# A change to a kernel

A Trainium2 kernel in raw Bass. Each change is traced through the code before it is run; then its result is given, and at the end why.

## The inputs

The reference program's inputs, by name, type and shape:

~~~text
x: float32 [32, 128, 128]
fside_Bx8_0: float32 [32, 8]
condB_sharedgateprob: float32 [32]
itok_B_0_15: int32 [32]
itok_B_0_63: int32 [32]
itok_B_0_2: int32 [32]
L0_cond_Wg: float32 [8, 128, 512]
L0_cond_Wu: float32 [8, 128, 512]
L0_cond_Wd: float32 [8, 512, 128]
L0_cond_Sg: float32 [128, 512]
L0_cond_Su: float32 [128, 512]
L0_cond_Sd: float32 [512, 128]
L1_cond_fc1_w: float32 [512, 128]
L1_cond_fc1_b: float32 [512]
L1_cond_fc2_w: float32 [96, 512]
L1_cond_fc2_b: float32 [96]
L1_cond_experts_w: float32 [16, 32, 512]
L1_cond_experts_b: float32 [16, 32]
L2_cond_W: float32 [64, 128, 128]
L2_cond_b: float32 [64, 128]
L3_cond_Wi0: float32 [5, 128, 512]
L3_cond_Wi1: float32 [5, 128, 512]
L3_cond_Wo: float32 [5, 512, 128]
L3_cond_sWi0: float32 [128, 512]
L3_cond_sWi1: float32 [128, 512]
L3_cond_sWo: float32 [512, 128]
L3_cond_g0: float32 [256, 128]
L3_cond_g1: float32 [128, 2]
~~~

## The kernel

This version passes the check below. Parts that the changes do not touch are left out, as marked.

~~~python
from contextlib import ExitStack
import concourse.bass as bass
from concourse import mybir
F32 = mybir.dt.float32
F32R = mybir.dt.float32r
I32 = mybir.dt.int32
ALU = mybir.AluOpType
ACT = mybir.ActivationFunctionType
P = 128
B = 32
GB = 4
GT = GB * P
NG = B // GB
NPAIR = NG // 2
FC = 4
F = FC * P
# ... lines 17 to 20 left out
SHARED = P - PART
E2 = 64
E3 = 5
WSET = 3 * F
# ... lines 25 to 27 left out
SET_AT = [2 * WSET, 0]
RING_AT = 4 * WSET
EXP_AT = 2 * WSET
EXP_STEP = 4 * F
RBUF = RING_AT + 2 * FC * 2 * GT
LAST_RING = (NPAIR - 1) % 2 * 2
GATE_STEPS = 12
def reach(eng, sem, value):
    if isinstance(value, int) and value <= 0:
        return
    eng.wait_ge(sem, value)
def build_kernel(nc, x, fside, sgate, idx1, idx2, idx3, Wg, Wu, Wd, Sg, Su, Sd,
                 fc1_w, fc1_b, fc2_w, fc2_b, ex_w, ex_b, W2, b2,
                 Wi0, Wi1, Wo, sWi0, sWi1, sWo, g0, g1, out):
    with ExitStack() as ctx:
# ... lines 43 to 46 left out
        def sem(name):
            return ctx.enter_context(nc.semaphore(name))
        psG = [bank("psG0"), bank("psG1")]
        psU = [bank("psU0"), bank("psU1")]
        psY = [bank("psY0"), bank("psY1")]
        psX = [bank("psX0"), bank("psX1")]
        xT = sb("xT", [P, B * P])
        xhi = sb("xhi", [P, B * P], F32R)
        xlo = sb("xlo", [P, B * P], F32R)
# ... lines 56 to 58 left out
        hid = sb("hid", [P, 4, GT])
        h1 = sb("h1", [P, 2, FC, GT])
        ident = sb("ident", [P, P])
# ... lines 62 to 76 left out
        g1b = sb("g1b", [P, 2, P])
        g0s = sb("g0s", [P, 2, P])
# ... lines 79 to 88 left out
        gE = sb("gE", [P, 2 * GB])
        gS = sb("gS", [P, 2 * GB])
        ghid = sb("ghid", [P, 2 * GB])
        glog = sb("glog", [P, 2, 2 * GB])
# ... lines 93 to 100 left out
        gw = sb("gw", [P, 2, 2 * GB])
        h1f = h1[:, :, :, :].rearrange("p a c n -> p (a c n)")
        xtok = h1f.rearrange("p (b d) -> p b d", b=B)
        hT = h1f[:, 0:2 * F].rearrange("p (a n) -> p a n", a=2)
        esb = h1f[:, 2 * F:6 * F].rearrange("p (a j n) -> p a j n", a=2 * 2, j=GB)
        osb = h1f[:, 6 * F:8 * F].rearrange("p (a j n) -> p a j n", a=2, j=GB)
        w2f = w2[:, :, :, :, :].rearrange("p a j c n -> p (a j c n)")
        z = w2f[:, 0:2 * GT].rearrange("p (a j n) -> p a j n", a=2, j=GB)
        part = z
        last_e = w2f[:, 6 * GT:8 * GT].rearrange("p (a j n) -> p a j n", a=2, j=GB)
        ssb = w2f[:, 2 * GT:6 * GT].rearrange("p (a j n) -> p a j n", a=2 * 2, j=GB)
# ... lines 112 to 114 left out
        def wset(par, lo, q, c):
            at = SET_AT[par] + lo * WSET + q * F + c * P
            return rbuf[:, at:at + P]
        def shid(c, lo):
            return (xlo if lo else xhi)[:, c * GT:(c + 1) * GT]
# ... lines 120 to 125 stand in the diff
        raw_in = [sem("raw_in0"), sem("raw_in1")]
        cat_in = [sem("cat_in0"), sem("cat_in1")]
        wo_in, e0_in, out_sem = sem("wo_in"), sem("e0_in"), [sem("out_sem0"), sem("out_sem1")]
        ident_ok, hot_ok = sem("ident_ok"), sem("hot_ok")
        xt_ready, xt_done, xhi_done, xlo_done = sem("xt_ready"), sem("xt_done"), sem("xhi_done"), sem("xlo_done")
        sg_hi, gates_ok, g1b_ok = sem("sg_hi"), sem("gates_ok"), sem("g1b_ok")
        tr_ready, tr_done, fc1hi_ok, fc1lo_ok, fc2_ok = (sem("tr_ready"), sem("tr_done"), sem("fc1hi_ok"),
                                                         sem("fc1lo_ok"), sem("fc2_ok"))
        bias_ready, bias_ok = sem("bias_ready"), sem("bias_ok")
        whi_done, wlo_done = sem("whi_done"), sem("wlo_done")
        g_ready, u_ready, d_done = sem("g_ready"), sem("u_ready"), sem("d_done")
        silu_done, mul_done, hi_done, lo_done, y_added = (sem("silu_done"), sem("mul_done"), sem("hi_done"),
                                                          sem("lo_done"), sem("y_added"))
        fc_ready, gelu_done, l1_ready, l2_ready = sem("fc_ready"), sem("gelu_done"), sem("l1_ready"), sem("l2_ready")
        x1hi, x1lo, x2_done, x3_done, w2_ready = (sem("x1hi"), sem("x1lo"), sem("x2_done"), sem("x3_done"),
                                                  sem("w2_ready"))
        p_in, last_in = [sem("p_in0"), sem("p_in1")], sem("last_in")
        phi_done, plo_done = sem("phi_done"), sem("plo_done")
        xshi, xslo = sem("xshi"), sem("xslo")
# ... lines 145 to 151 stand in the diff
        @block.sync
        def _(sp):
            def load_raw(par, gate, up, down, free):
                if free is not None:
                    sp.wait_ge(wlo_done, free)
                for q, w in ((0, gate), (1, up)):
                    sp.dma_start(raw[:, par, q * F:(q + 1) * F], w).then_inc(raw_in[par], 16)
                sp.dma_start(raw[:, par, 2 * F:3 * F].rearrange("p (c d) -> p c d", c=FC),
                             down.rearrange("(c p) d -> p c d", p=P)).then_inc(raw_in[par], 16)
# ... lines 161 to 167 stand in the diff
            sp.dma_start(raw[:, 0, 2 * F:3 * F].rearrange("p (c d) -> p c d", c=FC),
                         Sd.rearrange("(c p) d -> p c d", p=P)).then_inc(first_in[2], 16)
            load_x(2)
            sp.dma_start(gates[:, 0:B], sgate.partition_broadcast(P)).then_inc(small_in, 16)
            sp.dma_start(fs[:, :], fside.rearrange("b e -> (b e)").partition_broadcast(P)).then_inc(small_in, 16)
            for g in range(3, NG):
                load_x(g)
# ... lines 175 to 187 left out
            sp.dma_start(g0s[:, :, :], g0.rearrange("(a p) d -> p a d", p=P)).then_inc(g_in, 16)
# ... lines 189 to 191 left out
            with sp.Fori(1, NPAIR) as p:
# ... lines 193 to 207 left out
            def load_piece(half, e, free):
# ... lines 209 to 211 left out
                src = w[e] if isinstance(e, int) else w[bass.ds(e, 1)].rearrange("a d f -> (a d) f")
                sp.dma_start(raw[:, half, 0:F], src).then_inc(p_in[half], 16)
            sp.wait_ge(idx_in, 48)
            for half in range(2):
                for j in range(GB):
                    load_cat(bass.ds(half * GB + j, 1), half, j)
# ... lines 218 to 222 left out
            def load_cats(p, half):
                sp.wait_ge(l2_ready, 2 * p + half - 1)
                for j in range(GB):
                    load_cat(bass.ds(8 * p + (half * GB + j), 1), half, j)
            for half in range(2):
                load_piece(half, 1, half + 3)
            with sp.Fori(1, NPAIR - 1) as p:
                for half in range(2):
                    load_cats(p, half)
# ... lines 232 to 255 stand in the diff
            pool.wait_ge(ident_ok, 1)
            pool.affine_select(out=ident[:, :], in_=ident[:, :], compare_op=ALU.not_equal, fill=1.0, base=0,
                               pattern=[[-1, P]], channel_multiplier=1).then_inc(ident_ok, 1)
            pool.iota(row_id[:, :], pattern=[[0, 1]], base=0, channel_multiplier=1).then_inc(hot_ok, 1)
# ... lines 260 to 264 left out
            def expert_columns(b, half, j, free):
# ... lines 266 to 268 left out
                pool.tensor_copy(w2[:, half, j, :, SHARED:P],
                                 exT[:, bass.ds(n, 1), :, :].rearrange("p a c n -> p (a c) n")).then_inc(w2_ready, 1)
            for s in range(2 * GB):
                expert_columns(bass.ds(s, 1), s // GB, s % GB, None)
            with pool.Fori(1, NPAIR) as p:
                for s in range(2 * GB):
# ... lines 275 to 282 stand in the diff
                sc.activation(rbuf[:, SET_AT[0] + q * F:SET_AT[0] + (q + 1) * F], raw[:, 0, q * F:(q + 1) * F],
                              ACT.Copy).then_inc(whi_done, 1)
            def slot(p, s, hi=True, gu=True):
                T, c = 64 * p + s, s % FC
                if gu:
                    sc.wait_ge(g_ready, T + 1)
                    reach(sc, mul_done, T - 1)
                    sc.activation(act[:, c % 2, :], psG[c % 2][:, :], ACT.Silu).then_inc(silu_done, 1)
                if hi:
                    sc.wait_ge(mul_done, T)
                    reach(sc, d_done, T - 8)
                    k = (s - 1) % FC
                    sc.activation(ring((s - 1) // FC % 2, k, 0), hid[:, k, :], ACT.Copy).then_inc(hi_done, 1)
            def split_third(p, r, third):
                par = (r + 1) % 2
                sc.wait_ge(raw_in[par], 48 * p + 48 * ((r + 1 + par) // 2))
                reach(sc, d_done, 64 * p + TILES * r)
                at = SET_AT[par] + third * F
                sc.activation(rbuf[:, at:at + F], raw[:, par, third * F:(third + 1) * F], ACT.Copy) \
                    .then_inc(whi_done, 1)
            def round_(p, r):
                for t in range(TILES):
                    s = TILES * r + t
                    slot(p, s, hi=s > 0)
                    if r == 0 and t - 1 in X_TILE:
                        x_hi(X_TILE.index(t - 1) + 1)
                    if t % 8 == 1 and t > 8:
# ... lines 310 to 316 stand in the diff
            sc.wait_ge(tr_done, 6)
            sc.activation(fc1hi[:, :], fc1T[:, :], ACT.Copy).then_inc(fc1hi_ok, 1)
            with sc.Fori(0, NE // 2) as p:
                for r in (1, 2):
                    round_(p, r)
            def split_x1(g):
                sc.wait_ge(y_added, 4 * g + (TL0 - TILES + 4))
                sc.wait_ge(u_ready, 4 * g + (TL0 - TILES + 4))
                sc.activation(xhi[:, bass.ds(g * GT, GT)], xT[:, bass.ds(g * GT, GT)], ACT.Copy).then_inc(x1hi, 1)
            def l1_slot(g, half, e, last_expert=False):
                for c in range(FC):
                    sc.wait_ge(fc_ready, 4 * g + (c + 1))
                    if c == 0:
                        reach(sc, l1_ready, 4 * g - 4)
                    sc.activation(h1[:, half, c, :], psG[c % 2][:, :], ACT.Gelu, bias=fc1b[:, c:c + 1]) \
                        .then_inc(gelu_done, 1)
                    if c == (3 if isinstance(g, int) and g == 0 else 1):
                        sc.wait_ge(p_in[half], 16 * e + 16)
                        sc.wait_ge(d_done, TL0)
                        at = EXP_AT + half * 2 * F
                        sc.activation(rbuf[:, bass.ds(e * EXP_STEP + at, F)], raw[:, half, 0:F], ACT.Copy) \
                            .then_inc(phi_done, 1)
                    if c == 3 and (not isinstance(g, int) or g + 2 < NG):
                        split_x1(g + 2)
                if last_expert:
                    for w in range(2):
                        sc.wait_ge(last_in, 32)
                        at = EXP_AT + (E3 - 1) * EXP_STEP + w * 2 * F
                        sc.activation(rbuf[:, at:at + F], raw[:, w, F:2 * F], ACT.Copy).then_inc(phi_done, 1)
# ... lines 346 to 354 left out
            def split_x3(g, half):
                sc.wait_ge(x3_done, 4 * g + 4)
                reach(sc, u3, 8 * g - 8)
                sc.activation(xs_hi[:, half, :], xT[:, bass.ds(g * GT, GT)], ACT.Copy).then_inc(xshi, 1)
# ... lines 359 to 361 left out
            def l3_slot(g, half, first=False, last=False, stream=True, mix=None):
                for k in range(8):
                    K = 8 * g + k
                    if stream:
                        sc.wait_ge(g3, K + 1)
                        reach(sc, mul3, K - 1)
                        sc.activation(act[:, k % 2, :], psG[k % 2][:, :], ACT.Gelu_apprx_tanh).then_inc(gelu3, 1)
                        if k % 2 == 1:
                            q = 4 * g + (k - 1) // 2
                            sc.wait_ge(mul3, K)
                            reach(sc, d_done, q - 3 + TL0)
                            sc.activation(shid((k - 1) // 2, 0), hid[:, (k - 1) % 4, :], ACT.Copy).then_inc(shi, 1)
                    if k % 2 == 0 and (not first or k >= 4) and (stream or k < 4):
                        r = 4 * g + (k // 2 - 2)
                        sc.wait_ge(t_ready, r + 1)
                        reach(sc, e_done, r - 1)
                        sc.activation(hT[:, (k // 2) % 2, :], psX[0][:, :], ACT.Copy).then_inc(t_out, 1)
                    if k == 1 and mix is not None:
                        gate_tanh(mix)
                    if k == 1 and not first:
                        sc.wait_ge(d_done, 4 * g + TL0)
                        sc.activation(ssb[:, bass.ds((g + 3) % 4, 1), :, :].rearrange("p a j n -> p (a j n)"),
                                      psY[0][:, :], ACT.Copy) \
                            .then_inc(s_out, 1)
                    if k == 4 and not first:
                        sc.wait_ge(e_done, 4 * g)
                        sc.activation(esb[:, bass.ds((g + 3) % 4, 1), :, :].rearrange("p a j n -> p (a j n)"),
                                      psY[1][:, :], ACT.Copy) \
                            .then_inc(e_out, 1)
                    if k == 2 and not last and stream:
                        split_x3(g + 1, 1 - half)
            def gate_tanh(p):
                sc.wait_ge(gate_dve, GATE_STEPS * p + 6)
                sc.activation(gtanh[:, :, :], gdiff[:, :, :], ACT.Tanh, scale=0.5).then_inc(gate_act, 1)
            l3_slot(0, 0, first=True)
            l3_slot(1, 1)
            with sc.Fori(1, NPAIR - 1) as p:
                l3_slot(2 * p, 0)
                l3_slot(2 * p + 1, 1, mix=p - 1)
# ... lines 401 to 406 stand in the diff
                sc.activation(last_e[:, n // GB, n % GB, :], esb[:, LAST_RING + n // GB, n % GB, :], ACT.Identity,
                              scale=gw[:, 0, n:n + 1]).then_inc(last_scaled, 1)
        @block.vector
# ... lines 410 to 421 stand in the diff
                ve.wait_ge(*((whi_done, q) if q else (sg_hi, 1)))
                ve.wait_ge(first_in[q], 16)
                split_lo(rbuf[:, SET_AT[0] + WSET + q * F:SET_AT[0] + WSET + (q + 1) * F],
                         raw[:, 0, q * F:(q + 1) * F], rbuf[:, SET_AT[0] + q * F:SET_AT[0] + (q + 1) * F], wlo_done)
            def weigh():
                ve.wait_ge(small_in, 32)
                ve.tensor_scalar(omg[:, :], gates[:, 0:B], -1.0, 1.0, ALU.mult, ALU.add).then_inc(gates_ok, 1)
                ve.wait_ge(gates_ok, 1)
                ve.tensor_tensor(gates[:, B:ROUNDS * B].rearrange("p (e b) -> p e b", e=NE),
                                 fs[:, :].rearrange("p (b e) -> p e b", e=NE),
                                 omg[:, :].unsqueeze(1).to_broadcast([P, NE, B]), ALU.mult).then_inc(gates_ok, 1)
            def add_piece(p, s):
                T, c = 64 * p + s, s % FC
                ve.wait_ge(d_done, T - (8 - FC) - c)
                xb = xT[:, (s - 8) % B * P:((s - 8) % B + 1) * P]
                ve.scalar_tensor_tensor(out=xb, in0=psY[s // FC % 2][:, c * P:(c + 1) * P],
                                        scalar=gates[:, bass.ds(T - 8, 1)], in1=xb,
                                        op0=ALU.mult, op1=ALU.add).then_inc(y_added, 1)
            def lo_part(p, s):
# ... lines 441 to 443 left out
                reach(ve, d_done, T - 8)
                split_lo(ring(half, k, 1), hid[:, k, :], ring(half, k, 0), lo_done)
            def slot(p, s, head=False):
# ... lines 447 to 450 left out
                ve.tensor_tensor(hid[:, c, :], act[:, c % 2, :], psU[c % 2][:, :], ALU.mult).then_inc(mul_done, 1)
# ... lines 452 to 455 left out
            def third_lo(p, r, third):
                par = (r + 1) % 2
                ve.wait_ge(whi_done, 6 * p + (3 * (r + 1) + third))
                at = SET_AT[par] + third * F
                split_lo(rbuf[:, at + WSET:at + WSET + F], raw[:, par, third * F:(third + 1) * F],
                         rbuf[:, at:at + F], wlo_done)
            def l1_weights(i):
                ve.wait_ge(tr_ready, i + 1)
                if i < 4:
                    dst = exT[:, 4 * i:4 * i + 4, :, :].rearrange("p e c n -> p c e n")
                    src = psX[i % 2][:, :].rearrange("p (c e n) -> p c e n", c=FC, e=4)
                elif i == 4:
                    dst = w2[:, 0, 0, :, 0:SHARED]
                    src = psX[0][:, 0:FC * SHARED].rearrange("p (c n) -> p c n", c=FC)
                else:
                    dst, src = fc1T[:, :], psX[1][:, :]
                ve.tensor_copy(dst, src).then_inc(tr_done, 1)
# ... lines 473 to 479 left out
            def round_(p, r):
                for t in range(TILES):
                    s = TILES * r + t
                    slot(p, s, head=r == 0)
                    if r == 0:
                        if t == 0:
                            first_lo(2)
                        if t in X_TILE:
                            x_out(X_TILE.index(t) + 1)
                        if t - 2 in X_TILE:
                            x_lo(X_TILE.index(t - 2) + 1)
                        if t == 4:
                            weigh()
                        if t == 22:
                            one_hot()
                        if t - 1 in L1W_TILE:
# ... lines 496 to 506 stand in the diff
            ve.tensor_copy(bias1[:, :], psX[0][:, 0:B]).then_inc(bias_ok, 1)
            ve.tensor_copy(bias2[:, :], psX[1][:, 0:B]).then_inc(bias_ok, 1)
            for a in range(2):
                ve.tensor_copy(g1b[:, a, :], g1s[:, a:a + 1].to_broadcast([P, P])).then_inc(g1b_ok, 1)
            ve.wait_ge(fc1hi_ok, 1)
            split_lo(fc1lo[:, :], fc1T[:, :], fc1hi[:, :], fc1lo_ok)
# ... lines 513 to 515 left out
            def x1_lo(g):
                ve.wait_ge(x1hi, g + 1)
                split_lo(xlo[:, bass.ds(g * GT, GT)], xT[:, bass.ds(g * GT, GT)], xhi[:, bass.ds(g * GT, GT)], x1lo)
            def residual(g, src, bias, done):
                for j in range(GB):
                    xb = xT[:, bass.ds(g * GT + j * P, P)]
                    ve.scalar_tensor_tensor(out=xb, in0=src[:, j * P:(j + 1) * P],
                                            scalar=bias[:, bass.ds(4 * g + j, 1)], in1=xb,
                                            op0=ALU.add, op1=ALU.add).then_inc(done, 1)
            def x3_lo(g, half):
                ve.wait_ge(xshi, g + 1)
                split_lo(xs_lo[:, half, :], xT[:, bass.ds(g * GT, GT)], xs_hi[:, half, :], xslo)
            def add_l1(g):
                ve.wait_ge(l1_ready, 4 * g + 4)
                residual(g, psY[g % 2], bias1, x2_done)
# ... lines 531 to 533 left out
            def piece_lo(e, half, at_raw, count):
                ve.wait_ge(phi_done, count)
                at = EXP_AT + half * 2 * F
                split_lo(rbuf[:, e * EXP_STEP + (at + F):e * EXP_STEP + (at + 2 * F)], raw[:, half, at_raw:at_raw + F],
                         rbuf[:, e * EXP_STEP + at:e * EXP_STEP + (at + F)], plo_done)
            def l1_slot(g, half, e):
                if g >= 3:
                    add_l2(g - 3)
                if g + 2 < NG:
# ... lines 543 to 547 left out
                if g == NG - 1:
# ... lines 549 to 554 left out
            for at in range(8):
                add_piece(0, TL0 + at)
            ve.wait_ge(bias_ok, 2)
            ve.wait_ge(y_added, TL0)
            for g in range(NG):
                l1_slot(g, g % 2, g // 2)
            def gate_columns(p):
                ve.wait_ge(s_out, 2 * p + 2)
# ... lines 563 to 581 stand in the diff
                ve.wait_ge(gate_dve, GATE_STEPS * p + 5)
                ve.tensor_tensor(gdiff[:, :, :], glog[:, :, :], gmax[:, :].unsqueeze(1).to_broadcast([P, 2, 2 * GB]),
                                 ALU.subtract).then_inc(gate_dve, 1)
            def gate_weights(p):
                both = [P, 2, 2 * GB]
                ve.wait_ge(gate_act, p + 1)
                ve.tensor_scalar(gnum[:, :, :], gtanh[:, :, :], 1.0, None, ALU.add).then_inc(gate_dve, 1)
                ve.tensor_scalar(gden[:, :, :], gtanh[:, :, :], -1.0, 1.0, ALU.mult, ALU.add).then_inc(gate_dve, 1)
                ve.wait_ge(gate_dve, GATE_STEPS * p + 8)
                for a in range(2):
                    ve.tensor_tensor(gexp[:, a, :], gnum[:, a, :], gden[:, 1 - a, :], ALU.mult) \
                        .then_inc(*((gate_dve, 1) if a else (gate_half, 1)))
                ve.wait_ge(gate_half, p + 1)
                ve.wait_ge(gate_dve, GATE_STEPS * p + 9)
                ve.tensor_tensor(gsum[:, :], gexp[:, 0, :], gexp[:, 1, :], ALU.add).then_inc(gate_dve, 1)
                ve.wait_ge(gate_dve, GATE_STEPS * p + 10)
                ve.reciprocal(grec[:, :], gsum[:, :]).then_inc(gate_dve, 1)
                ve.wait_ge(gate_dve, GATE_STEPS * p + 11)
                ve.tensor_tensor(gw[:, :, :], gexp[:, :, :], grec[:, :].unsqueeze(1).to_broadcast(both), ALU.mult) \
                    .then_inc(gate_dve, 1)
                ve.wait_ge(gate_dve, GATE_STEPS * p + 12)
            def of_pair(buf, p, a, j):
                return buf[:, bass.ds(p % 2 * 2 + a, 1), j, :].rearrange("p a n -> p (a n)")
            def mix_shared(p, a):
                reach(ve, z_ready, 2 * p)
                for j in range(GB):
                    n = a * GB + j
                    ve.scalar_tensor_tensor(out=z[:, a, j, :], in0=of_pair(ssb, p, a, j), scalar=gw[:, 1, n:n + 1],
                                            in1=xT[:, bass.ds(p * (2 * GT) + n * P, P)],
                                            op0=ALU.mult, op1=ALU.add).then_inc(z_done, 1)
            def mix_expert(p, a):
                ve.wait_ge(z_ready, 2 * p + a + 1)
                reach(ve, out_sem[a], 16 * p)
                for j in range(GB):
                    n = a * GB + j
                    ve.scalar_tensor_tensor(out=osb[:, a, j, :], in0=of_pair(esb, p, a, j), scalar=gw[:, 0, n:n + 1],
                                            in1=psX[1][:, j * P:(j + 1) * P],
                                            op0=ALU.mult, op1=ALU.add).then_inc(o_done, 1)
            def mix(p, half, k):
                if (half, k) == (0, 6):
                    gate_columns(p)
                if (half, k) == (0, 7):
                    gate_relu(p)
                if (half, k) == (1, 0):
                    gate_max(p)
                if (half, k) == (1, 2):
                    gate_weights(p)
                    mix_shared(p, 0)
                if (half, k) == (1, 3):
                    mix_shared(p, 1)
                if (half, k) == (1, 5):
                    mix_expert(p, 0)
                if (half, k) == (1, 7):
                    mix_expert(p, 1)
            def l3_slot(g, half, p=None):
                for k in range(8):
# ... lines 638 to 640 left out
                    if k % 2 == 0:
                        reach(ve, slo, 4 * g + (k // 2 - 1))
                    else:
                        reach(ve, t_ready, 4 * g + (k // 2 - 1))
                    ve.tensor_tensor(hid[:, k % 4, :], act[:, k % 2, :], psU[k % 2][:, :], ALU.mult).then_inc(mul3, 1)
                    if k % 2 == 1:
                        ve.wait_ge(shi, 4 * g + (k // 2 + 1))
                        split_lo(shid(k // 2, 1), hid[:, (k - 1) % 4, :], shid(k // 2, 0), slo)
                    if isinstance(g, int) and g == 0 and k in after:
                        after[k]()
                    if p is not None:
                        mix(p, half, k)
                    if k == 3 and not (isinstance(g, int) and g == NG - 1):
                        x3_lo(g + 1, 1 - half)
            add_l2(NG - 3)
            after = {2: lambda: add_l2(NG - 2), 4: lambda: add_l1(NG - 1), 6: lambda: add_l2(NG - 1)}
            for half in range(2):
                l3_slot(half, half)
            with ve.Fori(1, NPAIR - 1) as p:
                for half in range(2):
                    l3_slot(2 * p + half, half, p - 1)
# ... lines 662 to 686 stand in the diff
                pe.matmul(bank_, whi, mhi, start=start, stop=False)
                pe.matmul(bank_, wlo, mhi, start=False, stop=False)
                return pe.matmul(bank_, whi, mlo, start=False, stop=stop)
# ... lines 690 to 696 stand in the diff
            def down(p, s):
                T, c, half = 64 * p + s, s % FC, (s - 4) // FC % 2
                dpar = (s - 4) // TILES % 2
                pe.wait_ge(lo_done, T - 3)
                if c == 0:
                    reach(pe, y_added, T - 8)
                three(psY[half][:, :], wset(dpar, 0, 2, c), wset(dpar, 1, 2, c),
                      ring(half, c, 0), ring(half, c, 1), c == 0, c == FC - 1).then_inc(d_done, 1)
            def slot(p, s, head=False):
                T, c, wpar, col = 64 * p + s, s % FC, s // TILES % 2, s % TILES // FC * GT
                for q, bank_, free, done in ((0, psG, silu_done, g_ready), (1, psU, mul_done, u_ready)):
                    reach(pe, free, T - 1)
# ... lines 709 to 719 stand in the diff
                          xhi[:, col:col + GT], xlo[:, col:col + GT], True, True).then_inc(done, 1)
                if not head or s >= 4:
                    down(p, s)
            def l1_weights(i):
                reach(pe, tr_done, i - 1)
                for c in range(FC):
                    if i < 4:
                        mm = pe.transpose(psX[i % 2][:, c * P:(c + 1) * P], exraw[:, i, c * P:(c + 1) * P],
                                          ident[:, :])
                    elif i == 4:
                        mm = pe.transpose(psX[0][:, c * SHARED:(c + 1) * SHARED], fc2raw[:, c * P:(c + 1) * P],
                                          ident[0:SHARED, 0:SHARED])
# ... lines 732 to 741 stand in the diff
                if t in X_TILE:
# ... lines 743 to 749 stand in the diff
            pe.wait_ge(tr_done, 6)
            pe.matmul(psX[0][:, 0:B], table1[:, :], hot[0:E1, 0, :], start=True, stop=True).then_inc(bias_ready, 1)
            pe.matmul(psX[1][:, 0:B], table2[:, :], hot[:, 1, :], start=True, stop=True).then_inc(bias_ready, 1)
            with pe.Fori(0, NE // 2) as p:
                for r in (1, 2):
# ... lines 755 to 757 left out
            def l1_down(g, half, c):
                if c == 0:
                    pe.wait_ge(gelu_done, 4 * g + 4)
                    if isinstance(g, int) and g == 0:
                        pe.wait_ge(y_added, TL0)
                    else:
                        reach(pe, x2_done, 4 * g - 4)
                pe.wait_ge(w2_ready, 4 * g + (c + 1))
                for i in range(FC):
                    mm = pe.matmul(psY[half][:, c * P:(c + 1) * P], w2[:, half, c, i, :],
                                   h1[:, half, i, c * P:(c + 1) * P], start=i == 0, stop=i == FC - 1)
                mm.then_inc(l1_ready, 1)
            def l2(g, half, p):
                pe.wait_ge(x2_done, 4 * g + 4)
                pe.wait_ge(cat_in[half], 64 * p)
                for j in range(GB):
                    mm = pe.matmul(psX[half][:, j * P:(j + 1) * P], wcat[:, half, j, :],
                                   xT[:, bass.ds(g * GT + j * P, P)], start=True, stop=True)
                mm.then_inc(l2_ready, 1)
            def fc1(c):
                return fc1hi[:, c * P:(c + 1) * P], fc1lo[:, c * P:(c + 1) * P]
            def last_downs():
# ... lines 780 to 785 left out
                for c in range(FC):
                    down(0, TL0 + c)
                    if c < 2:
                        pe.wait_ge(x1lo, 1)
                        pe.matmul(psG[c][:, :], fc1(c)[0], xlo[:, 0:GT], start=False, stop=True).then_inc(fc_ready, 1)
                    else:
                        pe.wait_ge(gelu_done, c - 1)
                        three(psG[c % 2][:, :], *fc1(c), xhi[:, 0:GT], xlo[:, 0:GT], True, True).then_inc(fc_ready, 1)
# ... lines 794 to 813 left out
            def expert_in(g, half, j):
                n = expert_of(g, j)
                mhi, mlo = xs_hi[:, half, j * P:(j + 1) * P], xs_lo[:, half, j * P:(j + 1) * P]
                for bank_, w, free, done in ((psG, 0, gelu3, g3), (psU, 1, mul3, u3)):
# ... lines 818 to 820 left out
                    three(bank_[1][:, :], mhi, mlo, whi, wlo, True, True).then_inc(done, 1)
            def shared_in(g, half, c):
                for bank_, q, free, done in ((psG, 0, gelu3, g3), (psU, 1, mul3, u3)):
                    reach(pe, free, 8 * g + (2 * c - 1))
                    three(bank_[0][:, :], wset(1, 0, q, c), wset(1, 1, q, c), xs_hi[:, half, :], xs_lo[:, half, :],
                          True, True).then_inc(done, 1)
            def shared_down(g, c):
                pe.wait_ge(slo, 4 * g + (c + 1))
                if c == 0:
                    reach(pe, s_out, g)
                mm = three(psY[0][:, :], wset(1, 0, 2, c), wset(1, 1, 2, c), shid(c, 0), shid(c, 1),
                           c == 0, c == FC - 1)
                mm.then_inc(d_done, 1)
            def turn(g, j):
                pe.wait_ge(mul3, 8 * g + (2 * j + 2))
                reach(pe, t_out, 4 * g + j)
                for c in range(FC):
                    mm = pe.transpose(psX[0][:, c * P:(c + 1) * P], hid[:, (2 * j + 1) % 4, c * P:(c + 1) * P],
                                      ident[:, :])
                mm.then_inc(t_ready, 1)
            def expert_down(g, j):
                n = expert_of(g, j)
                pe.wait_ge(t_out, 4 * g + (j + 1))
                if j == 0:
                    reach(pe, e_out, g)
                for c in range(FC):
                    mm = pe.matmul(psY[1][:, j * P:(j + 1) * P], hT[:, j % 2, c * P:(c + 1) * P],
# ... lines 848 to 853 stand in the diff
                    reach(pe, o_done, 8 * p)
# ... lines 855 to 870 stand in the diff
                        reach(pe, o_done, 8 * p + 4 * a)
                        for j in range(GB):
                            mm = pe.transpose(psX[1][:, j * P:(j + 1) * P], z[:, a, j, :], ident[:, :])
                        mm.then_inc(z_ready, 1)
            def l3_slot(g, half, p=None, first=False, stream=True):
                for k in range(8):
# ... lines 877 to 885 left out
                    if k % 2 == 1:
                        if (not first or k >= 5) and (stream or k <= 3):
                            expert_down(*((g, k // 2 - 2) if k >= 5 else (g - 1, k // 2 + 2)))
                        if (not first or k >= 3) and (stream or k <= 1):
                            turn(*((g, k // 2 - 1) if k >= 3 else (g - 1, FC - 1)))
                    if p is not None:
                        mix(p, half, k)
            def rest_of_l1(k):
                if k < GB:
                    l1_down(NG - 1, 1, k)
                if k == 1:
                    l2(NG - 2, 0, NPAIR)
                    pe.wait_ge(x2_done, 4 * (NG - 1))
                if k == 3:
                    pe.wait_ge(x3_done, 4 * (NG - 1))
                if k == 5:
                    l2(NG - 1, 1, NPAIR)
# ... lines 903 to 908 left out
            with pe.Fori(1, NPAIR - 1) as p:
                for half in range(2):
                    l3_slot(2 * p + half, half, p - 1)
            for half in range(2):
                l3_slot(NG - 2 + half, half, NPAIR - 2)
            def turn_last(bank_, src):
                for j in range(GB):
                    mm = pe.transpose(bank_[:, j * P:(j + 1) * P], src(j), ident[:, :])
                return mm
            p = NPAIR - 1
# ... lines 919 to 940 stand in the diff
        'L2_cond_W', 'L2_cond_b', 'L3_cond_Wi0', 'L3_cond_Wi1', 'L3_cond_Wo',
        'L3_cond_sWi0', 'L3_cond_sWi1', 'L3_cond_sWo', 'L3_cond_g0', 'L3_cond_g1']
def kernel(**inputs):
    import numpy as np
# ... lines 945 to 953 left out
    result = nc.dram_tensor("out_x", (B, P, P), mb.dt.float32, kind="ExternalOutput").ap()
# ... lines 955 to 957 left out
~~~

## The check

Each version is built for the chip and then run in the instruction-level simulator with its race detector on. The run must end, and the outputs must be finite and agree with the reference within bounds. A version can fail by a data race, a semaphore race, a deadlock, NaN or inf, wrong values, a read of memory that it has not written, or a refusal by the build. The simulator fills memory that was never written with NaN and refuses most reads of bytes that still belong to an earlier tile. The race detector takes semaphore waits and drains, with what follows from them, as order. Queue order serves between TensorE's matmuls and transposes, except in the row-tile case below; on another engine it does not order a compute instruction's write after an earlier compute instruction's read, whatever the distance. It also counts as data races, when nothing orders them, two engines on one PSUM bank and 32-partition quadrant, reads included; two matmuls from different row tiles of one tiling mode into one bank and quadrant; and two Pool instructions in which different Q7 cores both read or both write the same 16 partitions, the cores being counted from each operand's start partition. A wait on an engine's compute instruction covers its earlier compute instructions. Most reads of SBUF or PSUM bytes last written under another tensor's name are refused, padding included.

## Change 1, to the kernel above

~~~diff
--- before.py
+++ after.py
@@ -120,6 +120,7 @@
         def ring(half, c, lo):
             at = RING_AT + (half * FC + c) * 2 * GT + lo * GT
             return rbuf[:, at:at + GT]
+        x0_in = [sem("x0_in0"), sem("x0_in1")]
         x_in = [sem(f"x_in{g}") for g in range(NG)]
         small_in, idx_in, l1w_in, g_in = sem("small_in"), sem("idx_in"), sem("l1w_in"), sem("g_in")
         first_in = [sem("first_in0"), sem("first_in1"), sem("first_in2")]
@@ -145,7 +146,7 @@
         g3, u3, gelu3, mul3 = sem("g3"), sem("u3"), sem("gelu3"), sem("mul3")
         shi, slo, s_out = sem("shi"), sem("slo"), sem("s_out")
         t_ready, t_out, e_done, e_out = sem("t_ready"), sem("t_out"), sem("e_done"), sem("e_out")
-        gate_pe, gate_dve, gate_half, gate_act, last_scaled, last_turned, z_done, z_ready, o_done = (sem("gate_pe"), sem("gate_dve"), sem("gate_half"), sem("gate_act"), sem("last_scaled"), sem("last_turned"),
+        gate_pe, gate_dve, gate_half, gate_act, last_scaled, last_turned, last_x3, z_done, z_ready, o_done = (sem("gate_pe"), sem("gate_dve"), sem("gate_half"), sem("gate_act"), sem("last_scaled"), sem("last_turned"), sem("last_x3"),
                                                                 sem("z_done"), sem("z_ready"), sem("o_done"))
         TL0 = ROUNDS * TILES
         block = ctx.enter_context(nc.Block())
@@ -161,7 +162,9 @@
             def load_x(g):
                 sp.dma_start(xtok[:, g * GB:(g + 1) * GB, :],
                              x[g * GB:(g + 1) * GB].rearrange("b n d -> n b d")).then_inc(x_in[g], 16)
-            load_x(0)
+            for i in range(2):
+                sp.dma_start(xtok[:, 2 * i:2 * i + 2, :], x[2 * i:2 * i + 2].rearrange("b n d -> n b d")) \
+                    .then_inc(x0_in[i], 16)
             sp.dma_start(raw[:, 0, 0:F], Sg).then_inc(first_in[0], 16)
             sp.dma_start(raw[:, 0, F:2 * F], Su).then_inc(first_in[1], 16)
             load_x(1)
@@ -232,24 +235,23 @@
                     load_piece(half, p + 1, 2 * p + half + 3)
             for half in range(2):
                 load_cats(NPAIR - 1, half)
-            def store(p, half):
-                last = isinstance(p, int)
-                sp.wait_ge(o_done, 2 * GB * p + (half + 1 if last else GB * (half + 1)))
-                b0 = 8 * p + half * GB
-                dst = out[b0:b0 + GB] if last else out[bass.ds(b0, GB)]
-                sp.dma_start(dst.rearrange("b n d -> n b d"), osb[:, half, :, :]).then_inc(out_sem[half], 16)
             def finish_pair(p):
                 sp.wait_ge(e_out, 2 * p + 2)
                 sp.dma_start(e0r[:, :], esb[0:1, bass.ds(p % 2 * 2, 2), :, :].rearrange("o a j n -> o (a j) n")) \
                     .then_inc(e0_in, 16)
                 for half in range(2):
-                    store(p, half)
+                    sp.wait_ge(o_done, 2 * GB * p + GB * (half + 1))
+                    sp.dma_start(out[bass.ds(8 * p + half * GB, GB)].rearrange("b n d -> n b d"),
+                                 osb[:, half, :, :]).then_inc(out_sem[half], 16)
             with sp.Fori(0, NPAIR - 1) as p:
                 finish_pair(p)
+            for i in range(4):
+                sp.wait_ge(o_done, 2 * GB * (NPAIR - 1) + i + 1)
+                b0 = B - 2 * GB + 2 * i
+                sp.dma_start(out[b0:b0 + 2].rearrange("b n d -> n b d"),
+                             osb[:, i // 2, i % 2 * 2:i % 2 * 2 + 2, :]).then_inc(out_sem[i // 2], 16)
             for half in range(2):
-                store(NPAIR - 1, half)
-            for half in range(2):
-                sp.wait_ge(out_sem[half], 16 * NPAIR)
+                sp.wait_ge(out_sem[half], 16 * (NPAIR + 1))
         @block.gpsimd
         def _(pool):
             pool.memset(ident[:, :], 0.0).then_inc(ident_ok, 1)
@@ -275,8 +277,12 @@
                     expert_columns(bass.ds(8 * p + s, 1), s // GB, s % GB, 8 * p + (s - 7))
         @block.scalar
         def _(sc):
+            def x0_hi(i):
+                sc.wait_ge(xt_done, i + 1)
+                sc.activation(xhi[:, 2 * i * P:2 * (i + 1) * P], xT[:, 2 * i * P:2 * (i + 1) * P], ACT.Copy) \
+                    .then_inc(xhi_done, 1)
             def x_hi(g):
-                sc.wait_ge(xt_done, g + 1)
+                sc.wait_ge(xt_done, g + 2)
                 sc.activation(xhi[:, g * GT:(g + 1) * GT], xT[:, g * GT:(g + 1) * GT], ACT.Copy).then_inc(xhi_done, 1)
             def first_hi(q):
                 sc.wait_ge(first_in[q], 16)
@@ -310,7 +316,8 @@
                         split_third(p, r, t // 8 - 1)
             sc.wait_ge(ident_ok, 2)
             sc.activation(act[0:1, 0, 0:1], ident[0:1, 0:1], ACT.Silu)
-            x_hi(0)
+            for i in range(2):
+                x0_hi(i)
             for q in (1, 2):
                 first_hi(q)
             round_(0, 0)
@@ -401,6 +408,10 @@
             l3_slot(NG - 2, 0)
             l3_slot(NG - 1, 1, last=True, mix=NPAIR - 2)
             l3_slot(NG, 0, stream=False)
+            for a in range(2):
+                sc.wait_ge(last_turned, 3 + a)
+                sc.wait_ge(slo, FC * NG)
+                sc.activation(hid[:, 2 * a, :], psG[a][:, :], ACT.Copy).then_inc(last_x3, 1)
             gate_tanh(NPAIR - 1)
             sc.wait_ge(gate_dve, GATE_STEPS * NPAIR)
             for n in range(2 * GB):
@@ -410,12 +421,20 @@
         def _(ve):
             def split_lo(dst, value, hi, done):
                 ve.tensor_tensor(dst, value, hi.bitcast(F32), ALU.subtract).then_inc(done, 1)
+            def x0_out(i):
+                ve.wait_ge(xt_ready, i + 1)
+                ve.tensor_copy(xT[:, 2 * i * P:2 * (i + 1) * P], (psX[0], psY[0])[i][:, 0:2 * P]).then_inc(xt_done, 1)
+            def x0_lo(i):
+                ve.wait_ge(xhi_done, i + 1)
+                ve.wait_ge(xt_done, i + 1)
+                at = slice(2 * i * P, 2 * (i + 1) * P)
+                split_lo(xlo[:, at], xT[:, at], xhi[:, at], xlo_done)
             def x_out(g):
-                ve.wait_ge(xt_ready, g + 1)
+                ve.wait_ge(xt_ready, g + 2)
                 ve.tensor_copy(xT[:, g * GT:(g + 1) * GT], psX[g % 2][:, :]).then_inc(xt_done, 1)
             def x_lo(g):
-                ve.wait_ge(xhi_done, g + 1)
-                ve.wait_ge(xt_done, g + 1)
+                ve.wait_ge(xhi_done, g + 2)
+                ve.wait_ge(xt_done, g + 2)
                 split_lo(xlo[:, g * GT:(g + 1) * GT], xT[:, g * GT:(g + 1) * GT], xhi[:, g * GT:(g + 1) * GT],
                          xlo_done)
             def first_lo(q):
@@ -496,11 +515,13 @@
                             l1_weights(L1W_TILE.index(t - 1))
                     if t % 8 == 2 and t > 8:
                         third_lo(p, r, t // 8 - 1)
-            x_out(0)
+            for i in range(2):
+                x0_out(i)
             ve.wait_ge(first_in[0], 16)
             ve.tensor_copy(rbuf[:, SET_AT[0]:SET_AT[0] + F], raw[:, 0, 0:F]).then_inc(sg_hi, 1)
             first_lo(0)
-            x_lo(0)
+            for i in range(2):
+                x0_lo(i)
             first_lo(1)
             round_(0, 0)
             ve.wait_ge(bias_ready, 2)
@@ -563,19 +584,13 @@
                 ve.tensor_copy(gS[:, :], ssb[:, bass.ds(p % 2 * 2, 2), :, 0:1].rearrange("p a j n -> p (a j n)")) \
                     .then_inc(gate_dve, 1)
                 ve.wait_ge(gate_pe, 3 * p + 1)
-                if isinstance(p, int) and p == NPAIR - 1:
-                    for a, bank_ in enumerate((psX[0], psX[1])):
-                        mm = ve.tensor_copy(gE[:, a * GB:(a + 1) * GB],
-                                            bank_[:, :].rearrange("p (j n) -> p j n", j=GB)[:, :, 0])
-                    mm.then_inc(gate_dve, 1)
-                else:
-                    ve.tensor_copy(gE[:, :], psX[1][:, 0:2 * GB]).then_inc(gate_dve, 1)
-            def gate_relu(p):
+                ve.tensor_copy(gE[:, :], psX[1][:, 0:2 * GB]).then_inc(gate_dve, 1)
+            def gate_relu(p, ps=psX[1]):
                 ve.wait_ge(gate_pe, 3 * p + 2)
-                ve.tensor_scalar(ghid[:, :], psX[1][:, 8:8 + 2 * GB], 0.0, None, ALU.max).then_inc(gate_dve, 1)
-            def gate_max(p):
+                ve.tensor_scalar(ghid[:, :], ps[:, 8:8 + 2 * GB], 0.0, None, ALU.max).then_inc(gate_dve, 1)
+            def gate_max(p, ps=psX[1]):
                 ve.wait_ge(gate_pe, 3 * p + 3)
-                ve.tensor_copy(glog[:, :, :], psX[1][:, 16:16 + 4 * GB].rearrange("p (a b) -> p a b", a=2)) \
+                ve.tensor_copy(glog[:, :, :], ps[:, 16:16 + 4 * GB].rearrange("p (a b) -> p a b", a=2)) \
                     .then_inc(gate_dve, 1)
                 ve.wait_ge(gate_dve, GATE_STEPS * p + 4)
                 ve.tensor_tensor(gmax[:, :], glog[:, 0, :], glog[:, 1, :], ALU.max).then_inc(gate_dve, 1)
@@ -662,25 +677,34 @@
             for half in range(2):
                 l3_slot(NG - 2 + half, half, NPAIR - 2)
             p = NPAIR - 1
-            for a in range(2):
-                ve.wait_ge(last_turned, a + 1)
-                ve.tensor_copy(hid[:, 2 * a, :], psG[a][:, :]).then_inc(z_done, 1)
-            gate_columns(p)
-            gate_relu(p)
-            gate_max(p)
+            ve.wait_ge(s_out, NG)
+            ve.tensor_copy(gS[:, :], ssb[:, LAST_RING:LAST_RING + 2, :, 0:1].rearrange("p a j n -> p (a j n)")) \
+                .then_inc(gate_dve, 1)
+            ve.wait_ge(last_turned, 1)
+            ve.tensor_copy(gE[:, 0:GB], psX[1][:, :].rearrange("p (j n) -> p j n", j=GB)[:, :, 0])
+            ve.wait_ge(gate_pe, 3 * p + 1)
+            ve.tensor_copy(gE[:, GB:2 * GB], psX[0][:, :].rearrange("p (j n) -> p j n", j=GB)[:, :, 0]) \
+                .then_inc(gate_dve, 1)
+            gate_relu(p, psY[0])
+            gate_max(p, psY[0])
             gate_weights(p)
-            ve.wait_ge(last_turned, 4)
-            ve.wait_ge(z_done, 8 * p + 2)
+            ve.wait_ge(last_turned, 5)
+            ve.wait_ge(last_x3, 2)
             for a in range(2):
                 ve.wait_ge(out_sem[a], 16 * p)
-                for j in range(GB):
-                    n = a * GB + j
-                    ve.scalar_tensor_tensor(out=part[:, a, j, :], in0=psU[a][:, j * P:(j + 1) * P],
-                                            scalar=gw[:, 1, n:n + 1], in1=hid[:, 2 * a, j * P:(j + 1) * P],
-                                            op0=ALU.mult, op1=ALU.add).then_inc(z_done, 1)
-                ve.wait_ge(last_scaled, (a + 1) * GB)
-                ve.wait_ge(z_done, 8 * p + 2 + (a + 1) * GB)
-                ve.tensor_tensor(osb[:, a, :, :], part[:, a, :, :], last_e[:, a, :, :], ALU.add).then_inc(o_done, 1)
+            for i in range(5):
+                if i < 4:
+                    for n in (2 * i, 2 * i + 1):
+                        a, j = n // GB, n % GB
+                        ve.scalar_tensor_tensor(out=part[:, a, j, :], in0=psU[a][:, j * P:(j + 1) * P],
+                                                scalar=gw[:, 1, n:n + 1], in1=hid[:, 2 * a, j * P:(j + 1) * P],
+                                                op0=ALU.mult, op1=ALU.add).then_inc(z_done, 1)
+                if i > 0:
+                    a, j = (i - 1) // 2, (i - 1) % 2 * 2
+                    ve.wait_ge(last_scaled, 2 * i)
+                    ve.wait_ge(z_done, 8 * p + 2 * i)
+                    ve.tensor_tensor(osb[:, a, j:j + 2, :], part[:, a, j:j + 2, :], last_e[:, a, j:j + 2, :], ALU.add) \
+                        .then_inc(o_done, 1)
         @block.tensor
         def _(pe):
             def three(bank_, whi, wlo, mhi, mlo, start, stop):
@@ -690,7 +714,7 @@
             pe.wait_ge(ident_ok, 2)
             def x_turn(g):
                 pe.wait_ge(x_in[g], 16)
-                reach(pe, xt_done, g - 1)
+                reach(pe, xt_done, g)
                 for j in range(GB):
                     mm = pe.transpose(psX[g % 2][:, j * P:(j + 1) * P], xtok[:, g * GB + j, :], ident[:, :])
                 mm.then_inc(xt_ready, 1)
@@ -709,11 +733,11 @@
                     whi, wlo = wset(wpar, 0, q, c), wset(wpar, 1, q, c)
                     if head and s == 0:
                         pe.wait_ge(*((sg_hi, 1) if q == 0 else (whi_done, 1)))
-                        pe.wait_ge(xhi_done, 1)
+                        pe.wait_ge(xhi_done, 2)
                         pe.matmul(bank_[0][:, :], whi, xhi[:, 0:GT], start=True, stop=False)
                         pe.wait_ge(wlo_done, q + 1)
                         pe.matmul(bank_[0][:, :], wlo, xhi[:, 0:GT], start=False, stop=False)
-                        pe.wait_ge(xlo_done, 1)
+                        pe.wait_ge(xlo_done, 2)
                         pe.matmul(bank_[0][:, :], whi, xlo[:, 0:GT], start=False, stop=True).then_inc(done, 1)
                         continue
                     three(bank_[c % 2][:, :], whi, wlo,
@@ -732,10 +756,14 @@
                     else:
                         mm = pe.transpose(psX[1][:, c * P:(c + 1) * P], fc1raw[:, c, :], ident[:, :])
                 mm.then_inc(tr_ready, 1)
-            x_turn(0)
+            for i in range(2):
+                pe.wait_ge(x0_in[i], 16)
+                for j in range(2):
+                    mm = pe.transpose((psX[0], psY[0])[i][:, j * P:(j + 1) * P], xtok[:, 2 * i + j, :], ident[:, :])
+                mm.then_inc(xt_ready, 1)
             for t in range(TILES):
                 if t % FC == 0 and t > 0:
-                    pe.wait_ge(xlo_done, t // FC + 1)
+                    pe.wait_ge(xlo_done, t // FC + 2)
                 if t == FC:
                     pe.wait_ge(wlo_done, 3)
                 slot(0, t, head=True)
@@ -743,7 +771,7 @@
                     x_turn(X_TILE.index(t) + 1)
                 if t == L1W_TILE[0]:
                     pe.wait_ge(l1w_in, 48)
-                    pe.wait_ge(xt_done, NG)
+                    pe.wait_ge(xt_done, NG + 1)
                 if t in L1W_TILE:
                     l1_weights(L1W_TILE.index(t))
             pe.wait_ge(hot_ok, 4)
@@ -848,6 +876,18 @@
                                    woe[:, bass.ds(n, 1), c, :].rearrange("p a n -> p (a n)"),
                                    start=c == 0, stop=c == FC - 1)
                 mm.then_inc(e_done, 1)
+            def gate_shared(p, ps=psX[1], steps=2):
+                pe.wait_ge(gate_dve, GATE_STEPS * p + steps)
+                pe.matmul(ps[:, 8:8 + 2 * GB], g0s[:, 1, :], gS[:, :], start=True, stop=False)
+            def gate_expert(p, ps=psX[1]):
+                pe.wait_ge(gate_dve, GATE_STEPS * p + 2)
+                pe.matmul(ps[:, 8:8 + 2 * GB], g0s[:, 0, :], gE[:, :], start=False, stop=True).then_inc(gate_pe, 1)
+            def gate_logits(p, ps=psX[1]):
+                pe.wait_ge(gate_dve, GATE_STEPS * p + 3)
+                for a in range(2):
+                    mm = pe.matmul(ps[:, 16 + a * 2 * GB:16 + (a + 1) * 2 * GB], g1b[:, a, :], ghid[:, :],
+                                   start=True, stop=True)
+                mm.then_inc(gate_pe, 1)
             def mix(p, half, k):
                 if (half, k) == (0, 6):
                     pe.wait_ge(e0_in, 16 * p + 16)
@@ -855,16 +895,10 @@
                     pe.matmul(psX[1][:, 0:2 * GB], e0r[:, :], ident[0:2 * GB, 0:2 * GB], start=True,
                               stop=True).then_inc(gate_pe, 1)
                 if (half, k) == (0, 7):
-                    pe.wait_ge(gate_dve, GATE_STEPS * p + 2)
-                    pe.matmul(psX[1][:, 8:8 + 2 * GB], g0s[:, 1, :], gS[:, :], start=True, stop=False)
-                    pe.matmul(psX[1][:, 8:8 + 2 * GB], g0s[:, 0, :], gE[:, :], start=False, stop=True) \
-                        .then_inc(gate_pe, 1)
+                    gate_shared(p)
+                    gate_expert(p)
                 if (half, k) == (1, 0):
-                    pe.wait_ge(gate_dve, GATE_STEPS * p + 3)
-                    for a in range(2):
-                        mm = pe.matmul(psX[1][:, 16 + a * 2 * GB:16 + (a + 1) * 2 * GB], g1b[:, a, :], ghid[:, :],
-                                       start=True, stop=True)
-                    mm.then_inc(gate_pe, 1)
+                    gate_logits(p)
                 for a in range(2):
                     if (half, k) == (1, 4 + 2 * a):
                         pe.wait_ge(z_done, 8 * p + (4 * a + 4))
@@ -919,22 +953,22 @@
             shared_down(NG - 1, FC - 1)
             expert_down(NG - 1, 2)
             turn(NG - 1, GB - 1)
+            pe.wait_ge(o_done, 8 * p)
+            pe.wait_ge(e_out, NG - 1)
+            turn_last(psX[1], lambda j: esb[:, LAST_RING, j, :]).then_inc(last_turned, 1)
+            pe.wait_ge(mul3, 8 * NG)
+            pe.wait_ge(s_out, NG - 1)
+            turn_last(psU[0], lambda j: ssb[:, LAST_RING, j, :]).then_inc(last_turned, 1)
+            expert_down(NG - 1, GB - 1)
             pe.wait_ge(gelu3, 8 * NG)
-            for a in range(2):
-                turn_last(psG[a], lambda j: xT[:, (8 * p + a * GB + j) * P:(8 * p + a * GB + j + 1) * P]) \
-                    .then_inc(last_turned, 1)
-            expert_down(NG - 1, GB - 1)
-            pe.wait_ge(mul3, 8 * NG)
-            pe.wait_ge(s_out, NG)
-            for a in range(2):
-                turn_last(psU[a], lambda j: ssb[:, LAST_RING + a, j, :]).then_inc(last_turned, 1)
-            pe.wait_ge(o_done, 8 * p)
-            for a in range(2):
-                pe.wait_ge(e_out, NG - 1 + a)
-                mm = turn_last(psX[a], lambda j: esb[:, LAST_RING + a, j, :])
-            mm.then_inc(gate_pe, 1)
-            mix(p, 0, 7)
-            mix(p, 1, 0)
+            turn_last(psG[0], lambda j: xT[:, (8 * p + j) * P:(8 * p + j + 1) * P]).then_inc(last_turned, 1)
+            gate_shared(p, psY[0], 1)
+            pe.wait_ge(e_out, NG)
+            turn_last(psX[0], lambda j: esb[:, LAST_RING + 1, j, :]).then_inc(gate_pe, 1)
+            turn_last(psG[1], lambda j: xT[:, (8 * p + GB + j) * P:(8 * p + GB + j + 1) * P]).then_inc(last_turned, 1)
+            gate_expert(p, psY[0])
+            turn_last(psU[1], lambda j: ssb[:, LAST_RING + 1, j, :]).then_inc(last_turned, 1)
+            gate_logits(p, psY[0])
 _INS = ['x', 'fside_Bx8_0', 'condB_sharedgateprob', 'itok_B_0_15', 'itok_B_0_63', 'itok_B_0_2',
         'L0_cond_Wg', 'L0_cond_Wu', 'L0_cond_Wd', 'L0_cond_Sg', 'L0_cond_Su', 'L0_cond_Sd',
         'L1_cond_fc1_w', 'L1_cond_fc1_b', 'L1_cond_fc2_w', 'L1_cond_fc2_b', 'L1_cond_experts_w', 'L1_cond_experts_b',
~~~

### Trace

Step 1. Hunks in order.
- Adds `x0_in` (two semaphores) and `last_x3`.
- SP: group 0 of `xtok` is loaded by two DMAs of two blocks each.
- SP tail: `store` is dropped. Four two-block stores follow the loop, and the final wait is 16*(NPAIR+1).
- ACT: `x0_hi(0)`, `x0_hi(1)`; `x_hi` waits `g + 2`. At the tail ACT copies psG[a] into hid[:, 2a].
- DVE: `x0_out`, `x0_lo`; counts shift by one. `gate_columns` loses its last-pair case, `gate_relu` and `gate_max` take a bank, and the final mix is pipelined by two columns.
- PE: group 0 turns into psX[0] and psY[0]; `xt_done` and `xlo_done` counts shift. Gate helpers are split out, and the tail is reordered with the gate in psY[0].

Step 2. Constants: B=32, GB=4, NG=8, NPAIR=4, FC=4, P=128, GT=512, LAST_RING=(3%2)*2=2.

Step 3. Head, PE to DVE. For i=0 PE waits `x0_in[0]` 16, turns blocks 0 and 1 into psX[0] columns 0..255, and raises `xt_ready` to 1. For i=1 it does blocks 2 and 3 into psY[0] and raises it to 2. DVE `x0_out(i)` waits i+1 and reads `(psX[0], psY[0])[i]` into xT columns 256i..256i+255. Could DVE read psX[0] while PE still writes that bank? The second half goes to psY[0], a different bank, so no. Each DMA has its own semaphore, as the Trainium skill's DMA page asks of in-flight transfers (one per slot).

Step 4. Who reuses psX[0] and psY[0]? `x_turn(2)` writes psX[0] after `reach(pe, xt_done, g)`, value 2, which covers `x0_out(0)`. For general g, the bank's last reader is `x_out(g-2)`, whose count is g, so g=7 needs 7 and waits 7. psY[0] is first rewritten by `down(0, 4)`, half (4-4)//4%2 = 0. Its printed wait is `lo_done` 1, which a DVE compute instruction after `x0_out(1)` raises, so it covers that read. Besides, slot 0 on PE has already passed `pe.wait_ge(xhi_done, 2)`; ACT's `x0_hi(1)` waited `xt_done` 2. The read is ordered before the write.

Step 5. Shifted counts. `x_out(g)` and `x_hi(g)` wait g+2 for g=1..7; totals of `xt_ready`, `xt_done`, `xhi_done`, `xlo_done` become 2+7=9. PE before tile t=4 waits `xlo_done` 3 (group 1), at t=16 it waits 6 (group 4), and at t=28 it waits 9 (group 7). L1 weights wait `xt_done` NG+1=9. Slot 0 waits `xhi_done` 2 and `xlo_done` 2 before using all 512 columns. Any unprinted waits on these, or on `x_in[0]`, which nothing increments now, cannot be checked.

Step 6. Head cycle? DVE does x0_out twice, `sg_hi`, `first_lo(0)`, x0_lo twice, `first_lo(1)`. ACT does x0_hi twice, then `first_hi`. From DVE and PE, ACT needs only `xt_done`; DVE needs `xhi_done` and, for `first_lo(1)`, `whi_done` afterwards, PE needs both. There is no cycle.

Step 7. PE tail by hand, p=3.
- `o_done` 24 and `e_out` 7, then esb[2] into psX[1], `last_turned` 1. esb[2] holds g=6, written at ACT l3_slot(7), k=4, the seventh `e_out`. psX[1]'s last reader is `mix_expert(2, 1)`, `o_done` 24.
- `mul3` 64 and `s_out` 7, then ssb[2] into psU[0], `last_turned` 2. ssb[2] is written at l3_slot(7), k=1: seventh `s_out`.
- `expert_down(7, 3)` waits `t_out` 32.
- `gelu3` 64, then xT blocks 24..27 into psG[0], `last_turned` 3.
- `gate_shared(p, psY[0], 1)` waits `gate_dve` 37.
- `e_out` 8, then esb[3] into psX[0], `gate_pe` 10. The last reader of psX[0] is ACT's hT copy r=31, `t_out` 32, already waited.
- xT blocks 28..31 into psG[1], `last_turned` 4.
- `gate_expert` waits 38, `gate_pe` 11.
- ssb[3] into psU[1], `last_turned` 5.
- `gate_logits` waits 39, `gate_pe` 12.

Step 8. Is ACT's read of psY[0] (the last ssb copy, `s_out` 8) ordered before `gate_shared` writes that bank? PE itself now waits only `s_out` 7. DVE executes `ve.wait_ge(s_out, NG)` before the gS copy that makes `gate_dve` 37, and PE waits 37. The chain holds, and it covers the later read of ssb[3] as well.

Step 9. The psY[0] group opens with start=True, and transposes into psX[0] and psG[1] run before the start=False matmul. The PSUM page limits a first_mm clear to its own bank, so the bits in psY[0] survive. `psU[1]` is likewise another bank. `gate_logits` later clears bits in psY[0], but its two matmuls each start their own group and the hidden values were already read before `gate_dve` 39. The printed `last_downs` also closes psG groups with other banks' matmuls between.

Step 10. `gate_dve` run for p=3: gS 37; the first gE half has no increment, the second gives 38; ghid 39; glog 40; gmax 41; gdiff 42; gnum 43; gden 44; gexp 45; gsum 46; grec 47; gw 48. The waits 40 to 48 match. PE's wait on 38 covers the unmarked first gE half, being an earlier instruction of that engine. gE[0:4] comes from psX[1] (a=0) and gE[4:8] from psX[0] (a=1), matching the turns.

Step 11. ACT's copies into hid. Readers and writers of hid[0] and hid[2]: DVE mul3 writes them, ACT's shid copies read them, `split_lo` reads them; `turn` reads only hid[1] and hid[3]. ACT waits `slo` FC*NG = 32, and DVE's last `split_lo` came after `shi` 32. Thus even ACT's own earlier reads, which queue order would not protect, are covered through `shi` then `slo`. PE's psG writes: `last_turned` 3 for psG[0], 4 for psG[1]; both agree with step 7. DVE reads hid after `last_x3` 2.

Step 12. Tail cycle? ACT at `last_turned` 4 needs PE past `gate_dve` 37 and `e_out` 8. 37 needs `s_out` 8 only, and both ACT increments precede this wait. DVE's `gate_weights` waits `gate_act` 4, from `gate_tanh(3)`, which follows the copies and needs `gate_dve` 42. 42 needs `gate_pe` 12, which needs nothing later from ACT. It drains.

Step 13. Final mix. `z_done` starts at 24 with no hid copies counted. Iteration i=1 waits 26, i=2 28, i=4 32, while the products of the next pair only add. `last_scaled` 2i covers n up to 2i-1. `part` reads one PSUM operand, psU[a], after `last_turned` 5; hid is SBUF, so the one-PSUM-input rule is met. z's earlier PE readers were passed at `z_ready` 6 in `mix_expert`. part (w2f 0..2GT), ssb (2..6GT) and last_e (6..8GT) are disjoint.

Step 14. Stores. `o_done` 25..28; b0 = 24, 26, 28, 30; osb[i//2, (i%2)*2 ...] matches a=(i-1)//2 on DVE. `out_sem[a]` is 48 before osb is rewritten, later 80 = 16*5. Two stores share a semaphore at the end, but only the full total is waited on.

Step 15. Weighing. No printed line shows a fault. The riskiest access is the gate matmul into psY[0] under an indirect wait, closed by `ve.wait_ge(s_out, NG)` ahead of the gS copy; next is the hid overwrite, closed by `sc.wait_ge(slo, FC * NG)`. The remaining doubt lies in unprinted waits on the shifted counters. The forecast is a pass.

Verdict before the run: it passes the check (chance of passing: 88 in 100).

### Result

The version passed the check.

## Why change 1 passed

A near version failed with a data race:

~~~text
PsumBankConflict: PSUM bank conflict (core 0): PE WRITE(psX1) and the earlier DVE READ(psX1) both use PSUM bank 7, partitions 0-31, and nothing orders them: the earlier instruction is DVE instruction #1051 and engine PE is only synchronized with DVE instructions through #1050.
Prior Instruction I-4184 : DVE TensorCopy wait:S[gate_pe]>=R[DVE_tmp_4181] out=[dt.float32@gE_set:[[8, 128], [1, 8]]] in=[dt.float32@psX1_set:[[512, 128], [1, 8]]]  update:S[gate_dve]++1
[cut]
~~~

From that version to this one:

~~~diff
--- before.py
+++ after.py
@@ -877,6 +877,6 @@
                                    start=c == 0, stop=c == FC - 1)
                 mm.then_inc(e_done, 1)
-            def gate_shared(p, ps=psX[1]):
-                pe.wait_ge(gate_dve, GATE_STEPS * p + 1)
+            def gate_shared(p, ps=psX[1], steps=2):
+                pe.wait_ge(gate_dve, GATE_STEPS * p + steps)
                 pe.matmul(ps[:, 8:8 + 2 * GB], g0s[:, 1, :], gS[:, :], start=True, stop=False)
             def gate_expert(p, ps=psX[1]):
@@ -963,5 +963,5 @@
             pe.wait_ge(gelu3, 8 * NG)
             turn_last(psG[0], lambda j: xT[:, (8 * p + j) * P:(8 * p + j + 1) * P]).then_inc(last_turned, 1)
-            gate_shared(p, psY[0])
+            gate_shared(p, psY[0], 1)
             pe.wait_ge(e_out, NG)
             turn_last(psX[0], lambda j: esb[:, LAST_RING + 1, j, :]).then_inc(gate_pe, 1)
~~~

The easiest place to break is the split gate helper inside the loop. For pair p, `gate_columns` makes two DVE copies: gS raises `gate_dve` to 12p+1, then `ve.tensor_copy(gE[:, :], psX[1][:, 0:2 * GB])` reads psX[1] and raises it to 12p+2. `gate_shared(p)` then writes psX[1] columns 8 to 15. Those columns differ from the ones read, but it is one bank. By the PSUM page, VectorE and TensorE may not be in one bank and quadrant at once, and the check counts that as a race.

The near version waited `GATE_STEPS * p + 1`, which is only the gS copy. Its message fits: DVE #1051 is a copy of 8 psX1 columns into gE, while PE is synchronized only through #1050, likely the gS copy. The PE write is likely the `gate_shared` matmul, since the message does not name it. `steps=2` waits for 12p+2 and so covers the gE read.

The tail may keep `gate_shared(p, psY[0], 1)`, because its gE copies read psX[1] and psX[0], not psY[0]. ACT's last read of psY[0] is ordered by `ve.wait_ge(s_out, NG)` ahead of the gS copy that makes 37. The pass shows this in the simulator; the chip is not run.

The trace in hindsight. The forecast was right. Steps 7, 8 and 10 decided the tail: 37 suffices for psY[0], through `s_out` 8. The trace did not run the loop's `gate_shared(p)`, where the near version failed: step 1 notes only "Gate helpers are split out", and step 10 counts p=3 alone. So the default `steps=2` went unexamined. Steps 5 and 15 left open unprinted waits on the shifted counters and on `x_in[0]`; the pass settles that none of them breaks this check. The other closures (`slo` 32 before the hid overwrite, `out_sem` at 80) recount correctly.

To carry over. When a matmul sequence is split into helpers with separate waits and one helper serves two PSUM banks, check for each call that its wait covers the last read by another engine of that call's bank, whatever the columns.
